# # Reordering the attention half of a software-pipelined gated cross-attention and MoE kernel: slot schedule on the scalar, vector and tensor engines, and narrower waits in the score and attend matmuls

A Trainium2 kernel in raw Bass, reviewed for correctness before it was run.

## The reference

~~~python
import numpy as np
import jax
import jax.numpy as jnp
def _softmax(x, axis=-1):
    return jax.nn.softmax(x, axis=axis)
def _gelu(x):
    return jax.nn.gelu(x, approximate=True)
def _silu(x):
    return jax.nn.silu(x)
def _sigmoid(x):
    return jax.nn.sigmoid(x)
def _layernorm(x, axis=-1, eps=1e-05):
    m = jnp.mean(x, axis=axis, keepdims=True)
    v = jnp.var(x, axis=axis, keepdims=True)
    return (x - m) / jnp.sqrt(v + eps)
def _scatter_add(tgt, idx, src, axis=0):
    return tgt.at[idx].add(src)
def _segment_sum(src, seg, n):
    return jax.ops.segment_sum(src, seg, n)
kernel_name = 'mk_flamingo_gated_d1_seqx_r4_760823'
def setup_inputs(seed: int=0):
    np.random.seed(seed)
    _w = jnp.asarray
    def _rec_inputs():
        import jax
        import jax.numpy as jnp
        _rk = jax.random.key(seed)
        x = -0.0002928 + 1 * jax.random.normal(jax.random.fold_in(_rk, 1), (64, 256, 256), jnp.float32)
        _lenS = 256 - jax.random.randint(jax.random.fold_in(_rk, 7), (64,), 0, max(1, 256 // 4) + 1, jnp.int32)
        _lenS2 = 77 - jax.random.randint(jax.random.fold_in(_rk, 8), (64,), 0, max(1, 77 // 4) + 1, jnp.int32)
        _ctx_1024P = jax.random.normal(jax.random.fold_in(_rk, 11), (64, 16, 256), jnp.float32)
        _ctx_1024c = jax.random.dirichlet(jax.random.fold_in(_rk, 511), 0.3 * jnp.ones((16,), jnp.float32), (64, 77))
        _ctx_1024t = jnp.einsum('bsk,bkd->bsd', _ctx_1024c, _ctx_1024P)
        _ctx_1024t = _ctx_1024t * jax.lax.rsqrt(jnp.mean(jnp.square(_ctx_1024t)) + 1e-12) * 0.953939
        ctx_1024 = -1.39393e-06 + 0.999914 * (_ctx_1024t + 0.3 * jax.random.normal(jax.random.fold_in(_rk, 611), (64, 77, 256), jnp.float32))
        _g = jax.random.normal(jax.random.fold_in(_rk, 9001), (2, 1), jnp.float32)
        _g = jnp.sign(_g) * jnp.maximum(jnp.abs(_g), 1.0) + (_g == 0) * 1.0
        g_xattn = _g[0]
        g_ffn = _g[1]
        return (x, ctx_1024, g_xattn, g_ffn)
    x, ctx_1024, g_xattn, g_ffn = _rec_inputs()
    def _L0_xattn_setup():
        import jax, jax.numpy as jnp
        import numpy as np
        DIM = 256
        HEAD_DIM = 64
        NUM_HEADS = DIM // HEAD_DIM
        EPS = 1e-05
        def rms_norm(x, w):
            xf = x.astype(jnp.float32)
            n = xf * jax.lax.rsqrt(jnp.mean(xf * xf, axis=-1, keepdims=True) + EPS)
            return n.astype(x.dtype) * w.astype(x.dtype)
        key = jax.random.key(seed)
        ks = jax.random.split(key, 8)
        s = 1.0 / np.sqrt(DIM)
        return {'q_input': jax.random.normal(ks[0], (2, 512, DIM), dtype=jnp.float32), 'kv_input': jax.random.normal(ks[1], (2, 512, DIM), dtype=jnp.float32), 'Wq': jax.random.normal(ks[2], (DIM, DIM), dtype=jnp.float32) * s, 'Wkv': jax.random.normal(ks[3], (DIM, 2 * DIM), dtype=jnp.float32) * s, 'Wfc': jax.random.normal(ks[4], (DIM, DIM), dtype=jnp.float32) * s, 'fc_b': jnp.zeros((DIM,), dtype=jnp.float32), 'qn_w': jnp.ones((HEAD_DIM,), dtype=jnp.float32), 'kn_w': jnp.ones((HEAD_DIM,), dtype=jnp.float32)}
    _L0_xattn_all = _L0_xattn_setup()
    _L0_xattn_in = {k: v for k, v in _L0_xattn_all.items() if k in ('Wq', 'Wkv', 'Wfc', 'fc_b', 'qn_w', 'kn_w')}
    del _L0_xattn_all
    def _L0_ffn_setup():
        import jax, jax.numpy as jnp
        import numpy as np
        B, T, D, E, TOP_K = (4, 1024, 256, 8, 2)
        CAPACITY_FACTOR = 1.5
        key = jax.random.key(seed)
        k1, k2, k3 = jax.random.split(key, 3)
        x = jax.random.normal(k1, (B, T, D), dtype=jnp.float32)
        Wr = jax.random.normal(k2, (E, D), dtype=jnp.float32) * 0.02
        We = jax.random.normal(k3, (E, D, D), dtype=jnp.float32) * 0.02
        return {'x': x, 'Wr': Wr, 'We': We}
    _L0_ffn_all = _L0_ffn_setup()
    _L0_ffn_in = {k: v for k, v in _L0_ffn_all.items() if k in ('Wr', 'We')}
    del _L0_ffn_all
    return {'x': x, 'ctx_1024': ctx_1024, 'g_xattn': g_xattn, 'g_ffn': g_ffn, 'L0_xattn_Wq': _L0_xattn_in['Wq'], 'L0_xattn_Wkv': _L0_xattn_in['Wkv'], 'L0_xattn_Wfc': _L0_xattn_in['Wfc'], 'L0_xattn_fc_b': _L0_xattn_in['fc_b'], 'L0_xattn_qn_w': _L0_xattn_in['qn_w'], 'L0_xattn_kn_w': _L0_xattn_in['kn_w'], 'L0_ffn_Wr': _L0_ffn_in['Wr'], 'L0_ffn_We': _L0_ffn_in['We']}
def reference(x, ctx_1024, g_xattn, g_ffn, L0_xattn_Wq, L0_xattn_Wkv, L0_xattn_Wfc, L0_xattn_fc_b, L0_xattn_qn_w, L0_xattn_kn_w, L0_ffn_Wr, L0_ffn_We):
    import jax
    import jax.numpy as jnp
    def _L0_xattn_ref(q_input, kv_input, Wq, Wkv, Wfc, fc_b, qn_w, kn_w):
        import jax, jax.numpy as jnp
        import numpy as np
        DIM = 256
        HEAD_DIM = 64
        NUM_HEADS = DIM // HEAD_DIM
        EPS = 1e-05
        def rms_norm(x, w):
            xf = x.astype(jnp.float32)
            n = xf * jax.lax.rsqrt(jnp.mean(xf * xf, axis=-1, keepdims=True) + EPS)
            return n.astype(x.dtype) * w.astype(x.dtype)
        b, lq, _ = q_input.shape
        lk = kv_input.shape[1]
        q = (q_input @ Wq).reshape(b, lq, NUM_HEADS, HEAD_DIM)
        kv = kv_input @ Wkv
        k, v = jnp.split(kv, 2, axis=-1)
        k = k.reshape(b, lk, NUM_HEADS, HEAD_DIM)
        v = v.reshape(b, lk, NUM_HEADS, HEAD_DIM)
        q = rms_norm(q, qn_w)
        k = rms_norm(k, kn_w)
        scale = 1.0 / np.sqrt(HEAD_DIM)
        scores = jnp.einsum('bqhd,bkhd->bhqk', q, k) * scale
        attn = jax.nn.softmax(scores, axis=-1)
        x = jnp.einsum('bhqk,bkhd->bqhd', attn, v)
        x = x.reshape(b, lq, DIM)
        return x @ Wfc + fc_b
    def _L0_ffn_ref(x, Wr, We):
        import jax, jax.numpy as jnp
        import numpy as np
        B, T, D, E, TOP_K = (4, 1024, 256, 8, 2)
        CAPACITY_FACTOR = 1.5
        Bb, Tt, Dd = x.shape
        Ee = Wr.shape[0]
        K = TOP_K
        C = int(Tt * K / Ee * CAPACITY_FACTOR) + 1
        logits = jnp.einsum('btd,ed->bte', x, Wr)
        top_vals, top_idx = jax.lax.top_k(logits, K)
        w = jax.nn.softmax(top_vals, axis=-1)
        flat_e = top_idx.reshape(Bb, Tt * K)
        oh = jax.nn.one_hot(flat_e, Ee, dtype=jnp.int32)
        pos_all = jnp.cumsum(oh, axis=1) - oh
        pos = jnp.take_along_axis(pos_all, flat_e[..., None], axis=-1)[..., 0]
        keep = pos < C
        b_idx = jnp.arange(Bb, dtype=jnp.int32)[:, None]
        dst = (b_idx * Ee + flat_e) * C + pos
        dst = jnp.where(keep, dst, Bb * Ee * C).reshape(-1)
        x_rep = jnp.repeat(x, K, axis=1).reshape(-1, Dd)
        buf = jnp.zeros((Bb * Ee * C, Dd), dtype=x.dtype).at[dst].add(x_rep, mode='drop')
        expert_in = buf.reshape(Bb, Ee, C, Dd)
        expert_out = jnp.einsum('becd,edf->becf', expert_in, We)
        gathered = jnp.take(expert_out.reshape(Bb * Ee * C, Dd), dst, axis=0, mode='fill', fill_value=0.0)
        gathered = gathered.reshape(Bb, Tt, K, Dd)
        out = jnp.einsum('btk,btkd->btd', w, gathered)
        return out
    x = x + jnp.tanh(g_xattn[0]) * _L0_xattn_ref(_layernorm(x, axis=-1), ctx_1024, L0_xattn_Wq, L0_xattn_Wkv, L0_xattn_Wfc, L0_xattn_fc_b, L0_xattn_qn_w, L0_xattn_kn_w)
    x = x + jnp.tanh(g_ffn[0]) * _L0_ffn_ref(_layernorm(x, axis=-1), L0_ffn_Wr, L0_ffn_We)
    return x
_drawn_inputs = setup_inputs
def setup_inputs(seed=0):
    import zlib
    import numpy as np
    out = dict(_drawn_inputs(seed))
    spreads = {'L0_xattn_fc_b': (0.0, 0.1), 'L0_xattn_qn_w': (1.0, 0.2), 'L0_xattn_kn_w': (1.0, 0.2)}
    factors = {}
    for name, (base, spread) in spreads.items():
        noise = np.random.default_rng([zlib.crc32(name.encode()), seed]).standard_normal(out[name].shape)
        drawn = base * np.exp(spread * noise) if base else spread * noise
        out[name] = jnp.asarray(drawn.astype(out[name].dtype))
    for name, factor in factors.items():
        out[name] = (out[name] * factor).astype(out[name].dtype)
    return out
~~~

## The kernel before

This version passed the check below.

Parts that the change does not touch are left out, as marked.

~~~python
from contextlib import ExitStack
import concourse.bass as bass
from concourse import mybir
F32 = mybir.dt.float32
F32R = mybir.dt.float32r
BF16 = mybir.dt.bfloat16
ALU = mybir.AluOpType
ACT = mybir.ActivationFunctionType
AX = mybir.AxisListType
P = 128
B, LQ, D = 64, 256, 256
LK = 77
H, DH = 4, 64
E, TOPK = 8, 2
CAP = int(LQ * TOPK / E * 1.5) + 1
EPS = 1e-5
KC = D // P
BP = 2
PAIRS = B // BP
SUB = LQ // P
T = BP * SUB
TOK = T * P
HK = H * LK
SPLIT_TERMS = ((0, 0), (0, 1), (1, 0))
BIG = 3.0e38
# ... lines 26 to 40 left out
def build(nc, x, ctx_in, g_xattn, g_ffn, Wq, Wkv, Wfc, fc_b, qn_w, kn_w, Wr, We, out):
    es = ExitStack()
    with es:
        def sb(name, shape, dt=F32):
            return es.enter_context(nc.sbuf_tensor(name, shape, dt))
        def bank(name):
            return es.enter_context(nc.psum_tensor(name, [P, 512], F32))
        def sem(name):
            return es.enter_context(nc.semaphore(name))
        def sig(name, per_pair, unit=1):
            return Signal(sem(name), per_pair, unit)
        x_v = x.rearrange("(n b) (q s) d -> n q b (s d)", b=BP, s=SUB)
        out_v = out.rearrange("(n b) (q s) d -> n q b (s d)", b=BP, s=SUB)
        ctx_v = ctx_in.rearrange("(n b) k d -> n k b d", b=BP)
        ident = sb("ident", [P, P])
# ... lines 56 to 97 left out
        p_inv = sb("p_inv", [P, T, H])
        pT = sb("pT", [LK, 2, BP, H, SUB, P], F32R)
        oT = sb("oT", [P, 2, KC, TOK], F32R)
        x1 = sb("x1", [P, 2, T, D])
# ... lines 102 to 179 left out
        ssq_done = sig("ssq_done", 1)
        q_ve_done = sig("q_ve_done", 1)
        q_r_done = sig("q_r_done", 1)
        s_ps = sig("s_ps", T)
# ... lines 184 to 189 left out
        pT_hi = sig("pT_hi", T)
        pT_lo = sig("pT_lo", T)
        o_ps = sig("o_ps", KC)
        o_hi = sig("o_hi", KC)
# ... lines 194 to 208 left out
        GATE_STEPS = 8
        gate_chain = sig("gate_chain", GATE_STEPS)
        pos_done = sig("pos_done", 1)
        CH = T * E // 2
# ... lines 213 to 228 left out
        FRONT_WEIGHTS = 4
        STAGE0_USERS = 3
        SLOTS = T * E // 2
        GAP_STEP, ROUTE_STEPS = 9, 14
# ... lines 233 to 241 left out
        LOOPS = (PAIRS - 4) // 2
# ... lines 243 to 256 left out
        def _(sp):
# ... lines 258 to 284 left out
            def store(pair, b):
                for t in range(b * SUB, (b + 1) * SUB):
                    sp.wait_ge(y_done[t].sem, y_done[t].at(pair))
                    sp.sem_inc(waits_alone, 1)
                sp.dma_start(out_v[pair.n][:, b], y[:, b * SUB:(b + 1) * SUB].rearrange("p s d -> p (s d)")
                             ).then_inc(y_out[b].sem, 16)
            def step(m, p, f, ahead):
# ... lines 292 to 299 left out
        def _(pool):
# ... lines 301 to 313 left out
            def pow_m_half(dst, src, n, parts):
                return nc.gpsimd.tensor_tensor(dst, src, minus_half[0:parts, 0:n], ALU.pow)
            def ln1(f):
                pool.wait_ge(var1_done.sem, var1_done.at(f))
                pool.wait_ge(xn1_done.sem, xn1_done.before(f))
# ... lines 319 to 330 left out
            def q_rsqrt(f):
                pool.wait_ge(q_ve_done.sem, q_ve_done.at(f))
                pow_m_half(q_r[:].rearrange("p t h -> p (t h)"), q_ve[:], T * H, P
                           ).then_inc(q_r_done.sem, 1)
            def finish_tile(m, t):
# ... lines 336 to 346 left out
                pool.wait_ge(a_summed.sem, a_summed.at(m, 3 * t + 3))
                pool.wait_ge(y_out[t // SUB].sem, y_out[t // SUB].before(m))
                nc.gpsimd.tensor_tensor(y[:, t], a, acc_v[:, t], ALU.add).then_inc(y_done[t].sem, 1)
            pool.wait_ge(setup_v, 2)
            def slots(m, p, f):
                if f:
                    ln1(f)
                if p:
                    ln2(p)
# ... lines 356 to 378 left out
        def _(act):
# ... lines 380 to 388 left out
            def copy(dst, src, **kw):
                return nc.scalar.activation(dst, src, ACT.Copy, **kw)
            def ln1(f):
                act.wait_ge(shift1_done.sem, shift1_done.at(f))
                act.wait_ge(xT_ps.sem, xT_ps.before(f))
# ... lines 394 to 397 left out
            def ln2(p):
                act.wait_ge(shift2_done.sem, shift2_done.at(p))
                act.wait_ge(x2T_ps.sem, x2T_ps.before(p))
                for t in range(T):
                    nc.scalar.activation(xn2[:, t], x1[:, p.parity, t], ACT.Identity,
                                         scale=rstd2[:, t:t + 1], bias=shift2[:, t:t + 1]
                                         ).then_inc(xn2_done.sem, 1)
            def ctx_hi(f):
                act.wait_ge(cT_ps.sem, cT_ps.at(f))
                act.wait_ge(kv_ps.sem, kv_ps.before(f))
                copy(cT[:, 0], cT_psum.rearrange("p (k c) -> p k c", k=KC)).then_inc(cT_hi.sem, 1)
            def xT_part(f, k):
                act.wait_ge(xT_ps.sem, xT_ps.at(f, k + 1))
                act.wait_ge(q_ps.sem, q_ps.before(f))
                copy(xT[:, 0, k], xT_bank[k][:]).then_inc(xT_hi.sem, 1)
            def kv(f, b):
                act.wait_ge(kv_ps.sem, kv_ps.at(f, b + 1))
                act.wait_ge(k_ss_done.sem, k_ss_done.before(f))
                nc.scalar.activation(k_sq[:, b], kv_bank[b][0:LK, 0:D], ACT.Square
                                     ).then_inc(k_sq_done.sem, 1)
                act.wait_ge(o_ps.sem, o_ps.before(f))
                copy(vz_heads(0, b), v_heads(b)).then_inc(v_hi.sem, 1)
            def q(f, m):
                act.wait_ge(q_ps.sem, q_ps.at(f, m + 1))
                act.wait_ge(ssq_done.sem, ssq_done.before(f))
                nc.scalar.activation(q_sq[:, m], q_bank[m][:], ACT.Square).then_inc(q_sq_done.sem, 1)
                act.wait_ge(s_ps.sem, s_ps.before(f))
                copy(qT[:, 0, m], q_bank[m][:]).then_inc(q_hi.sem, 1)
            def k_part(f):
                act.wait_ge(kT_ps.sem, kT_ps.at(f))
                act.wait_ge(s_ps.sem, s_ps.before(f))
                for j in range(2):
                    h = slice(j * DH, (j + 1) * DH)
                    copy(kd[h, 0, :, :, j], kT_psum[h], scale=qk_w[h, 2:3]).then_inc(k_hi.sem, 1)
            def exps(f, t):
                act.wait_ge(s_bias_done.sem, s_bias_done.at(f, t + 1))
                if t == 0:
                    act.wait_ge(pT_ps.sem, pT_ps.before(f))
                for h in range(H):
                    ins = nc.scalar.activation(probs[:, t, h * LK:(h + 1) * LK],
                                               s_bank[t][:, h * LK:(h + 1) * LK], ACT.Exp,
                                               scale=q_r[:, t, h:h + 1], bias=s_bias[:, t, h:h + 1],
                                               accum_out=p_sum[:, t, h:h + 1])
                ins.then_inc(exp_done.sem, 1)
            def pT_part(f, t):
                act.wait_ge(pT_ps.sem, pT_ps.at(f, t + 1))
                act.wait_ge(o_ps.sem, o_ps.before(f))
                copy(pT[:, 0, t // SUB, :, t % SUB], s_bank[t][0:LK, :].rearrange("k (h q) -> k h q", h=H)
                     ).then_inc(pT_hi.sem, 1)
            def o_part(f, m):
                act.wait_ge(o_ps.sem, o_ps.at(f, m + 1))
                act.wait_ge(fc_ps.sem, fc_ps.before(f))
                copy(oT[:, 0, m], o_bank[m][:]).then_inc(o_hi.sem, 1)
            def x2T_part(p, k):
                act.wait_ge(x2T_ps.sem, x2T_ps.at(p, k + 1))
                act.wait_ge(moe_ps.sem, moe_ps.before(p, 2))
                act.wait_ge(lg_done.sem, lg_done.before(p, 2))
                copy(x2T[:, p.parity, 0, k], x2T_bank[k][:]).then_inc(x2T_hi.sem, 1)
            def router_exp(p):
                act.wait_ge(top2.sem, top2.at(p, GAP_STEP))
                act.wait_ge(gate_chain.sem, gate_chain.before(p))
                nc.scalar.activation(egap[:], gap[:], ACT.Exp).then_inc(egap_done.sem, 1)
            def experts(m, c):
                t = c // (E // 2)
                act.wait_ge(moe_ps.sem, moe_ps.at(m, c + 1))
                act.wait_ge(gate_chain.sem, gate_chain.at(m))
                act.wait_ge(y_done[(t + 2) % T].sem, tile_before_last(m, t))
                for i in range(2):
                    e = 2 * (c % (E // 2)) + i
                    ins = nc.scalar.activation(a_out[:, t % 2, (e // 4) * 2 + i],
                                               bkM[1][:, i * D:(i + 1) * D], ACT.Copy,
                                               scale=gate[:, m.parity, t, e:e + 1])
                ins.then_inc(a_ready.sem, 1)
            def slot(k, m, p, f):
                if k == 0 and p:
                    o_part(p, 1)
                if f:
                    if k == 1:
                        ctx_hi(f)
                    if k == 2:
                        ln1(f)
                    if k == 3:
                        kv(f, 0)
                    if k == 4:
                        xT_part(f, 0)
                        xT_part(f, 1)
                        kv(f, 1)
                if k == 5 and p:
                    ln2(p)
                if f:
                    if k == 6:
                        q(f, 0)
                    if k == 7:
                        q(f, 1)
                if k == 7 and p:
                    x2T_part(p, 0)
                    x2T_part(p, 1)
                if k == 8 and f:
                    k_part(f)
                if k == 10 and p:
                    router_exp(p)
                if f:
                    if k == 10:
                        exps(f, 0)
                        exps(f, 1)
                    if k == 11:
                        exps(f, 2)
                        exps(f, 3)
                    if k == 13:
                        pT_part(f, 0)
                        pT_part(f, 1)
                    if k == 14:
                        pT_part(f, 2)
                        pT_part(f, 3)
                    if k == 15:
                        o_part(f, 0)
                if m and k % 2:
                    experts(m, k)
            def fill():
                for f, p in ((Pair(0, 0), None), (Pair(0, 1), Pair(0, 0))):
                    for k in range(SLOTS):
                        slot(k, None, p, f)
            def step(m, p, f, ahead):
                for k in range(SLOTS):
                    slot(k, m, p, f)
            pipeline(act, fill, step)
        @block.vector
        def _(dve):
            dve.memset(kd[:].bitcast(F32).rearrange("p a b c d e -> p (a b c d e)"), 0.0).then_inc(setup_v, 1)
            dve.wait_ge(tanh_ready, 1)
            nc.vector.tensor_scalar(bias_g[:], bias_bc[:], tanh_g[:, 0:1], None, ALU.mult).then_inc(setup_v, 1)
            dve.memset(vz[:].bitcast(F32).rearrange("p a b c d -> p (a b c d)"), 0.0).then_inc(setup_v, 1)
            nc.vector.scalar_tensor_tensor(out=qk_w[:, 2:3], in0=qk_w[:, 0:1], scalar=float(DH) ** -0.5,
                                           in1=qk_w[:, 1:2], op0=ALU.mult, op1=ALU.mult).then_inc(setup_v, 1)
            dve.memset(head_ones[:], 0.0).then_inc(setup_v, 1)
            dve.wait_ge(setup_v, 5)
            for j in range(2):
                dve.memset(head_ones[j * DH:(j + 1) * DH, j:j + 1], 1.0).then_inc(setup_v, 1)
            for n, (view, _, scale, w) in enumerate(weights):
                dve.wait_ge(hi_ready, n + 1)
                if scale is None:
                    nc.vector.tensor_tensor(w[:, 1], view, w[:, 0].bitcast(F32), ALU.subtract
                                            ).then_inc(stage_used, 1)
                else:
                    nc.vector.scalar_tensor_tensor(out=w[:, 1], in0=view, scalar=scale,
                                                   in1=w[:, 0].bitcast(F32), op0=ALU.mult,
                                                   op1=ALU.subtract).then_inc(stage_used, 1)
            def lo(dst, src, hi):
                return nc.vector.tensor_tensor(dst, src, hi.bitcast(F32), ALU.subtract)
            def layernorm_stats(pair, src, stats, mv, ve, stats_done, var_done, tiles):
                for t in tiles:
                    nc.vector.bn_stats(stats[:, t], src[:, t]).then_inc(stats_done.sem, 1)
                for t in tiles:
                    dve.wait_ge(stats_done.sem, stats_done.at(pair, t + 1))
                    dve.sem_inc(waits_alone, 1)
                    nc.vector.bn_aggr(mv[:, t], stats[:, t]).then_inc(var_done.sem, 1)
                if tiles[-1] == T - 1:
                    dve.wait_ge(var_done.sem, var_done.at(pair, T))
                    nc.vector.tensor_scalar(ve[:], mv[:, :, 1], EPS, None, ALU.add).then_inc(var_done.sem, 1)
            def ln1(f):
                dve.wait_ge(x_in[f.parity], 16 * f.half + 16)
                dve.wait_ge(xn1_done.sem, xn1_done.before(f))
                layernorm_stats(f, x_sb[:, f.parity], stats1, mv1, ve1, stats1_done, var1_done, range(T))
            def shift(mv, rstd, dst):
                return nc.vector.scalar_tensor_tensor(out=dst, in0=mv[:, :, 0], scalar=-1.0, in1=rstd[:],
                                                      op0=ALU.mult, op1=ALU.mult)
            def ln1_shift(f):
                dve.wait_ge(rstd1_done.sem, rstd1_done.at(f))
                shift(mv1, rstd1, shift1[:]).then_inc(shift1_done.sem, 1)
            def ln2_shift(p):
# ... lines 568 to 581 left out
            def ctx_lo(f):
                dve.wait_ge(cT_hi.sem, cT_hi.at(f))
                lo(cT[:, 1], cT_psum.rearrange("p (k c) -> p k c", k=KC), cT[:, 0]).then_inc(cT_lo.sem, 1)
            def xT_part(f, k):
                dve.wait_ge(xT_hi.sem, xT_hi.at(f, k + 1))
                lo(xT[:, 1, k], xT_bank[k][:], xT[:, 0, k]).then_inc(xT_lo.sem, 1)
            def kv(f, b):
                dve.wait_ge(k_sq_done.sem, k_sq_done.at(f, b + 1))
                nc.vector.tensor_reduce(k_ss[:, b * H:(b + 1) * H], k_sq[:, b].rearrange("k (h d) -> k h d", d=DH),
# ... lines 591 to 593 left out
                if b == BP - 1:
                    dve.wait_ge(k_ss_done.sem, k_ss_done.at(f, BP))
                    nc.vector.tensor_scalar(k_ve[:], k_ss[:], 1.0 / DH, EPS, ALU.mult, ALU.add
                                            ).then_inc(k_ss_done.sem, 1)
            def k_scale(f):
                dve.wait_ge(k_r_done.sem, k_r_done.at(f))
                for b in range(BP):
# ... lines 601 to 612 left out
            def q(f, m):
                dve.wait_ge(q_hi.sem, q_hi.at(f, m + 1))
                lo(qT[:, 1, m], q_bank[m][:], qT[:, 0, m]).then_inc(q_lo.sem, 1)
            def q_mean(f):
                dve.wait_ge(ssq_done.sem, ssq_done.at(f))
                dve.wait_ge(q_r_done.sem, q_r_done.before(f))
                nc.vector.tensor_scalar(q_ve[:], ssq_ps, 1.0 / DH, EPS, ALU.mult, ALU.add
                                        ).then_inc(q_ve_done.sem, 1)
            def row_max(f, t):
                dve.wait_ge(s_ps.sem, s_ps.at(f, t + 1))
                dve.wait_ge(exp_done.sem, exp_done.before(f))
# ... lines 624 to 627 left out
                nc.vector.scalar_tensor_tensor(out=s_bias[:, t], in0=s_max[:, t], scalar=-1.0, in1=q_r[:, t],
                                               op0=ALU.mult, op1=ALU.mult).then_inc(s_bias_done.sem, 1)
            def normalise(f, t):
                dve.wait_ge(exp_done.sem, exp_done.at(f, t + 1))
                nc.vector.reciprocal(p_inv[:, t], p_sum[:, t]).then_inc(p_inv_done.sem, 1)
                dve.wait_ge(p_inv_done.sem, p_inv_done.at(f, t + 1))
                pr = probs[:, t].rearrange("p (h k) -> p h k", k=LK)
                nc.vector.tensor_tensor(pr, pr, p_inv[:, t].unsqueeze(2).to_broadcast([P, H, LK]), ALU.mult
                                        ).then_inc(probs_done.sem, 1)
            def pT_part(f, t):
                dve.wait_ge(pT_hi.sem, pT_hi.at(f, t + 1))
                lo(pT[:, 1, t // SUB, :, t % SUB], s_bank[t][0:LK, :].rearrange("k (h q) -> k h q", h=H),
                   pT[:, 0, t // SUB, :, t % SUB]).then_inc(pT_lo.sem, 1)
            def o_part(f, m):
                dve.wait_ge(o_hi.sem, o_hi.at(f, m + 1))
                lo(oT[:, 1, m], o_bank[m][:], oT[:, 0, m]).then_inc(o_lo.sem, 1)
# ... lines 644 to 673 left out
                    k = did(nc.vector.tensor_tensor(rank[:], eq[:], weight, ALU.mult))
                    after(k)
                    k = did(nc.vector.tensor_reduce(first[:], rank[:], AX.X, ALU.max))
                    after(k)
                    k = did(nc.vector.tensor_tensor(mask[:, i], rank[:], bc(first[:]), ALU.is_equal))
                    after(k)
                    if i == 0:
                        k = did(nc.vector.scalar_tensor_tensor(out=lg2[:], in0=mask[:, 0], scalar=-BIG,
                                                               in1=lg[:], op0=ALU.mult, op1=ALU.add))
                        cur = lg2
                did(nc.vector.tensor_tensor(both[:], mask[:, 0], mask[:, 1], ALU.add))
                assert n[0] == ROUTE_STEPS, n[0]
            def gates(p):
                def did(ins):
                    ins.then_inc(gate_chain.sem, 1)
                def bc(a):
                    return a.unsqueeze(2).to_broadcast([P, T, E])
                dve.wait_ge(egap_done.sem, egap_done.at(p))
                did(nc.vector.tensor_scalar(den[:], egap[:], 1.0, None, ALU.add))
                dve.wait_ge(gate_chain.sem, gate_chain.at(p, 1))
                did(nc.vector.reciprocal(w_top[:, 0], den[:]))
                dve.wait_ge(gate_chain.sem, gate_chain.at(p, 2))
                did(nc.vector.tensor_tensor(w_top[:, 1], w_top[:, 0], egap[:], ALU.mult))
                did(nc.vector.tensor_tensor(g_part[:, 0], mask[:, 0], bc(w_top[:, 0]), ALU.mult))
                dve.wait_ge(gate_chain.sem, gate_chain.at(p, 3))
                did(nc.vector.tensor_tensor(g_part[:, 1], mask[:, 1], bc(w_top[:, 1]), ALU.mult))
                dve.wait_ge(gate_chain.sem, gate_chain.at(p, 5))
                did(nc.vector.tensor_tensor(g_all[:], g_part[:, 0], g_part[:, 1], ALU.add))
                dve.wait_ge(gate_chain.sem, gate_chain.at(p, 6))
                dve.wait_ge(pos_done.sem, pos_done.at(p))
                dve.wait_ge(v_added.sem, v_added.before(p, 2))
                dve.wait_ge(a_ready.sem, a_ready.before(p, 2))
                for b in range(BP):
                    did(nc.vector.scalar_tensor_tensor(
                        out=gate[:, p.parity, b * SUB:(b + 1) * SUB],
                        in0=pos_ps.rearrange("p (s b e) -> p b s e", s=SUB, b=BP)[:, b], scalar=float(CAP),
                        in1=g_all[:, b * SUB:(b + 1) * SUB], op0=ALU.is_lt, op1=ALU.mult))
            def experts(m, c):
                t, ep = c // (E // 2), c % (E // 2)
                dve.wait_ge(moe_ps.sem, moe_ps.at(m, c + 1))
                for i in range(2):
                    e = 2 * ep + i
                    if e == 0:
                        dve.wait_ge(gate_chain.sem, gate_chain.at(m))
                        dve.wait_ge(x1_done.sem, x1_done.at(m))
                        dve.wait_ge(y_done[t].sem, y_done[t].before(m))
                        src = x1[:, m.parity, t]
                    else:
                        dve.wait_ge(v_added.sem, v_added.at(m, c + i))
                        src = acc_v[:, t]
                    nc.vector.scalar_tensor_tensor(out=acc_v[:, t], in0=bkM[0][:, i * D:(i + 1) * D],
                                                   scalar=gate[:, m.parity, t, e:e + 1], in1=src,
                                                   op0=ALU.mult, op1=ALU.add).then_inc(v_added.sem, 1)
            def slot(k, m, p, f):
                if k == 0 and p:
                    o_part(p, 1)
                if k == 0 and f:
                    ln1(f)
                if k == 1 and f:
                    ctx_lo(f)
                if k == 1 and p:
                    residual(p, 0)
                if k == 1 and f:
                    ln1_shift(f)
                if k == 2 and p:
                    residual(p, 1)
                if k == 3 and f:
                    kv(f, 0)
                if k == 4 and p:
                    ln2_shift(p)
                if f:
                    if k == 4:
                        xT_part(f, 0)
                        xT_part(f, 1)
                        kv(f, 1)
                    if k == 6:
                        k_scale(f)
                        q(f, 0)
                    if k == 7:
                        q(f, 1)
                if k == 7 and p:
                    x2T_part(p, 0)
                    x2T_part(p, 1)
                if k == 8 and f:
                    k_part(f)
                    q_mean(f)
                if k == 9 and p:
                    route(p)
                if f:
                    if k == 10:
                        row_max(f, 0)
                        row_max(f, 1)
                    if k == 11:
                        row_max(f, 2)
                        row_max(f, 3)
                        normalise(f, 0)
                        normalise(f, 1)
                if k == 12 and p:
                    gates(p)
                if f:
                    if k == 12:
                        normalise(f, 2)
                        normalise(f, 3)
                    if k == 13:
                        pT_part(f, 0)
                        pT_part(f, 1)
                    if k == 14:
                        pT_part(f, 2)
                        pT_part(f, 3)
                    if k == 15:
                        o_part(f, 0)
                if m and k % 2 == 0:
                    experts(m, k)
            def fill():
                for f, p in ((Pair(0, 0), None), (Pair(0, 1), Pair(0, 0))):
                    for k in range(SLOTS):
                        slot(k, None, p, f)
            def step(m, p, f, ahead):
                for k in range(SLOTS):
                    slot(k, m, p, f)
            pipeline(dve, fill, step)
        @block.tensor
        def _(pe):
            pe.wait_ge(const_ready, 4 + E + 3)
            pe.wait_ge(setup_v, 7)
            pe.wait_ge(stage_used, FRONT_WEIGHTS)
            def moe(m, c):
                t, ep = c // (E // 2), c % (E // 2)
                if c == 0:
                    pe.wait_ge(stage_used, len(weights))
                    pe.wait_ge(x2T_lo.sem, x2T_lo.at(m))
                if c % 2 == 0:
                    pe.wait_ge(v_added.sem, v_added.at(m, c))
                else:
                    pe.wait_ge(a_ready.sem, a_ready.at(m, c // 2))
                lhs = x2T[:, m.parity]
                product(bkM[c % 2][:], [
                    ([lhs[:, a, k, t * P:(t + 1) * P] for a in range(2)],
                     [we[:, a, k, ep * 512:(ep + 1) * 512] for a in range(2)]) for k in range(KC)]).then_inc(moe_ps.sem, 1)
            def fc(p, i):
                pe.wait_ge(o_lo.sem, o_lo.at(p))
                for t in range(2 * i, 2 * i + 2):
                    mm = product(fc_bank[i][:, (t % 2) * D:(t % 2 + 1) * D], [
                        ([oT[:, a, m, t * P:(t + 1) * P] for a in range(2)],
                         [wfc[:, a, m] for a in range(2)]) for m in range(KC)])
                mm.then_inc(fc_ps.sem, 1)
            def ctx_transpose(f):
                pe.wait_ge(ctx_sem[f.parity], 16 * f.half + 16)
                pe.wait_ge(pT_lo.sem, pT_lo.before(f))
                for k in range(KC):
                    for b in range(BP):
                        c0 = (k * BP + b) * LK
                        tr = pe.transpose(cT_psum[:, c0:c0 + LK], ctx_sb[:, f.parity, b, k * P:(k + 1) * P],
                                          ident[0:LK, 0:LK])
                tr.then_inc(cT_ps.sem, 1)
            def x_transpose(f):
                pe.wait_ge(xn1_done.sem, xn1_done.at(f))
                pe.wait_ge(x1_done.sem, x1_done.before(f))
                for k in range(KC):
                    for t in range(T):
                        tr = pe.transpose(xT_bank[k][:, t * P:(t + 1) * P], xn1[:, t, k * P:(k + 1) * P],
                                          ident[:])
                    tr.then_inc(xT_ps.sem, 1)
            def kv(f, b):
                pe.wait_ge(cT_lo.sem, cT_lo.at(f))
                product(kv_bank[b][0:LK, :], [
                    ([cT[:, a, k, b * LK:(b + 1) * LK] for a in range(2)],
                     [wkv[:, a, k] for a in range(2)]) for k in range(KC)]).then_inc(kv_ps.sem, 1)
            def q(f, m):
                pe.wait_ge(xT_lo.sem, xT_lo.at(f))
                product(q_bank[m][:], [
                    ([wq[:, a, k, m * P:(m + 1) * P] for a in range(2)],
                     [xT[:, a, k] for a in range(2)]) for k in range(KC)]).then_inc(q_ps.sem, 1)
            def k_transpose(f):
                pe.wait_ge(kn_done.sem, kn_done.at(f))
                for b in range(BP):
                    for m in range(KC):
                        tr = pe.transpose(kT_psum[:, b, m], kn[:, b, m * P:(m + 1) * P], ident[0:LK, 0:LK])
                tr.then_inc(kT_ps.sem, 1)
            def q_squares(f):
                pe.wait_ge(q_sq_done.sem, q_sq_done.at(f))
                for t in range(T):
                    for m in range(KC):
                        c0 = t * H + m * 2
                        mm = pe.matmul(ssq_ps[:, c0:c0 + 2], q_sq[:, m, t * P:(t + 1) * P], head_ones[:],
                                       start=True, stop=True)
                mm.then_inc(ssq_done.sem, 1)
            def scores(f, t):
                pe.wait_ge(k_lo.sem, k_lo.at(f))
                pe.wait_ge(q_lo.sem, q_lo.at(f))
                pe.wait_ge(q_ve_done.sem, q_ve_done.at(f))
                for m in range(KC):
                    mm = product(s_bank[t][:, m * 2 * LK:(m + 1) * 2 * LK], [
                        ([qT[:, a, m, t * P:(t + 1) * P] for a in range(2)],
                         [kd[:, a, t // SUB, m].rearrange("p j k -> p (j k)") for a in range(2)])])
                mm.then_inc(s_ps.sem, 1)
            def p_transpose(f, t):
                pe.wait_ge(probs_done.sem, probs_done.at(f, t + 1))
                for h in range(H):
                    tr = pe.transpose(s_bank[t][0:LK, h * P:(h + 1) * P], probs[:, t, h * LK:(h + 1) * LK],
                                      ident[:])
                tr.then_inc(pT_ps.sem, 1)
            def attend(f, m, p):
                pe.wait_ge(pT_lo.sem, pT_lo.at(f))
                pe.wait_ge(v_lo.sem, v_lo.at(f))
                if m == 0 and p:
                    pe.wait_ge(gate_chain.sem, gate_chain.at(p))
                for b in range(BP):
                    mm = product(o_bank[m][:, b * LQ:(b + 1) * LQ], [
                        ([vz[:, a, b, m, j * P:(j + 1) * P] for a in range(2)],
                         [pT[:, a, b, 2 * m + j].rearrange("k s q -> k (s q)") for a in range(2)])
                        for j in range(2)])
                mm.then_inc(o_ps.sem, 1)
            def x2_transpose(p, k):
                pe.wait_ge(xn2_done.sem, xn2_done.at(p))
                pe.wait_ge(o_lo.sem, o_lo.at(p))
                for t in range(T):
                    tr = pe.transpose(x2T_bank[k][:, t * P:(t + 1) * P], xn2[:, t, k * P:(k + 1) * P],
                                      ident[:])
                tr.then_inc(x2T_ps.sem, 1)
            def logits(p):
                pe.wait_ge(x2T_lo.sem, x2T_lo.at(p))
                for t in range(T):
                    for k in range(KC):
                        for a in range(2):
                            mm = pe.matmul(lg_ps[:, t].rearrange("p a e -> p (a e)"),
                                           x2T[:, p.parity, a, k, t * P:(t + 1) * P],
                                           wr[:, k].rearrange("p a e -> p (a e)"),
                                           start=(k == 0 and a == 0), stop=(k == KC - 1 and a == 1))
                mm.then_inc(lg_done.sem, 1)
            def positions(p):
                pe.wait_ge(top2.sem, top2.at(p))
                mk = both[:].rearrange("p (b s) e -> p s b e", s=SUB)
                pe.matmul(pos_ps[:, 0:BP * E], before[:], mk[:, 0], start=True, stop=False)
                pe.matmul(pos_ps[:, 0:BP * E], before[:], mk[:, 1], start=False, stop=True)
                pe.matmul(pos_ps[:, BP * E:], upto[:], mk[:, 0], start=True, stop=False)
                pe.matmul(pos_ps[:, BP * E:], before[:], mk[:, 1], start=False, stop=True).then_inc(pos_done.sem, 1)
            def slot(k, m, p, f):
                if m:
                    moe(m, k)
                if p:
                    if k == 0:
                        fc(p, 0)
                    if k == 1:
                        fc(p, 1)
                if f:
                    if k == 0:
                        ctx_transpose(f)
                    if k == 2:
                        kv(f, 0)
                    if k == 3:
                        kv(f, 1)
                        x_transpose(f)
                    if k == 5:
                        q(f, 0)
                    if k == 6:
                        q(f, 1)
                    if k == 7:
                        k_transpose(f)
                        q_squares(f)
                if p:
                    if k == 6:
                        x2_transpose(p, 0)
                        x2_transpose(p, 1)
                    if k == 8:
                        logits(p)
                    if k == 11:
                        positions(p)
                if f:
                    if k == 9:
                        scores(f, 0)
                        scores(f, 1)
                    if k == 10:
                        scores(f, 2)
                        scores(f, 3)
                    if k == 12:
                        p_transpose(f, 0)
                        p_transpose(f, 1)
                    if k == 13:
                        p_transpose(f, 2)
                        p_transpose(f, 3)
                    if k == 14:
                        attend(f, 0, p)
                    if k == 15:
                        attend(f, 1, p)
            def fill():
                for f, p in ((Pair(0, 0), None), (Pair(0, 1), Pair(0, 0))):
                    for k in range(SLOTS):
                        slot(k, None, p, f)
            def step(m, p, f, ahead):
                for k in range(SLOTS):
                    slot(k, m, p, f)
            pipeline(pe, fill, step)
INPUTS = ["x", "ctx_1024", "g_xattn", "g_ffn", "L0_xattn_Wq", "L0_xattn_Wkv", "L0_xattn_Wfc",
          "L0_xattn_fc_b", "L0_xattn_qn_w", "L0_xattn_kn_w", "L0_ffn_Wr", "L0_ffn_We"]
def kernel(**inputs):
    import numpy as np
    import concourse.bacc as bacc
    from concourse.bass_utils import run_bass_kernel_spmd
    nc = bacc.Bacc("TRN2", target_bir_lowering=False, num_devices=1)
    arrays, args = {}, []
    for name in INPUTS:
        a = np.ascontiguousarray(inputs[name])
        arrays[f"in_{name}"] = a
        args.append(nc.dram_tensor(f"in_{name}", a.shape, mybir.dt.from_np(a.dtype), kind="ExternalInput").ap())
    out = nc.dram_tensor("out", (B, LQ, D), F32, kind="ExternalOutput").ap()
    build(nc, *args, out)
    result = run_bass_kernel_spmd(nc, [arrays], core_ids=[0])
    return result.results[0]["out"]
~~~

## The change

The change pulls the attention chain of the front pair earlier within the 16-slot step, so that scores, softmax, probability transposes and attend each start about a slot sooner. Both output splits then finish in the same step instead of spilling into the next one. The query square sums are issued ahead of the key transposes, and `q_mean` ahead of `k_part`, so that GpSimd can compute the query rstd while the keys are being scaled. Two waits are narrowed: only the last score tile waits for `q_ve_done`, and `attend` waits for the transposed probabilities one batch at a time.

~~~diff
--- before.py
+++ after.py
@@ -468,50 +468,48 @@
                                                bkM[1][:, i * D:(i + 1) * D], ACT.Copy,
                                                scale=gate[:, m.parity, t, e:e + 1])
                 ins.then_inc(a_ready.sem, 1)
             def slot(k, m, p, f):
-                if k == 0 and p:
-                    o_part(p, 1)
-                if f:
-                    if k == 1:
-                        ctx_hi(f)
-                    if k == 2:
-                        ln1(f)
-                    if k == 3:
-                        kv(f, 0)
-                    if k == 4:
-                        xT_part(f, 0)
-                        xT_part(f, 1)
-                        kv(f, 1)
+                if k == 1 and f:
+                    ctx_hi(f)
+                if k == 2 and f:
+                    ln1(f)
+                if k == 3 and f:
+                    kv(f, 0)
+                if k == 4 and f:
+                    xT_part(f, 0)
+                    xT_part(f, 1)
+                    kv(f, 1)
                 if k == 5 and p:
                     ln2(p)
-                if f:
-                    if k == 6:
-                        q(f, 0)
-                    if k == 7:
-                        q(f, 1)
+                if k == 6 and f:
+                    q(f, 0)
+                if k == 7 and f:
+                    q(f, 1)
                 if k == 7 and p:
                     x2T_part(p, 0)
                     x2T_part(p, 1)
                 if k == 8 and f:
                     k_part(f)
+                if k == 9 and f:
+                    exps(f, 0)
                 if k == 10 and p:
                     router_exp(p)
-                if f:
-                    if k == 10:
-                        exps(f, 0)
-                        exps(f, 1)
-                    if k == 11:
-                        exps(f, 2)
-                        exps(f, 3)
-                    if k == 13:
-                        pT_part(f, 0)
-                        pT_part(f, 1)
-                    if k == 14:
-                        pT_part(f, 2)
-                        pT_part(f, 3)
-                    if k == 15:
-                        o_part(f, 0)
+                if k == 10 and f:
+                    exps(f, 1)
+                    exps(f, 2)
+                if k == 11 and f:
+                    exps(f, 3)
+                if k == 12 and f:
+                    pT_part(f, 0)
+                    pT_part(f, 1)
+                if k == 13 and f:
+                    pT_part(f, 2)
+                    pT_part(f, 3)
+                if k == 14 and f:
+                    o_part(f, 0)
+                if k == 15 and f:
+                    o_part(f, 1)
                 if m and k % 2:
                     experts(m, k)
             def fill():
                 for f, p in ((Pair(0, 0), None), (Pair(0, 1), Pair(0, 0))):
@@ -724,10 +722,8 @@
                     nc.vector.scalar_tensor_tensor(out=acc_v[:, t], in0=bkM[0][:, i * D:(i + 1) * D],
                                                    scalar=gate[:, m.parity, t, e:e + 1], in1=src,
                                                    op0=ALU.mult, op1=ALU.add).then_inc(v_added.sem, 1)
             def slot(k, m, p, f):
-                if k == 0 and p:
-                    o_part(p, 1)
                 if k == 0 and f:
                     ln1(f)
                 if k == 1 and f:
                     ctx_lo(f)
@@ -740,49 +736,49 @@
                 if k == 3 and f:
                     kv(f, 0)
                 if k == 4 and p:
                     ln2_shift(p)
-                if f:
-                    if k == 4:
-                        xT_part(f, 0)
-                        xT_part(f, 1)
-                        kv(f, 1)
-                    if k == 6:
-                        k_scale(f)
-                        q(f, 0)
-                    if k == 7:
-                        q(f, 1)
+                if k == 4 and f:
+                    xT_part(f, 0)
+                    xT_part(f, 1)
+                    kv(f, 1)
+                if k == 6 and f:
+                    k_scale(f)
+                    q(f, 0)
+                if k == 7 and f:
+                    q(f, 1)
                 if k == 7 and p:
                     x2T_part(p, 0)
                     x2T_part(p, 1)
                 if k == 8 and f:
+                    q_mean(f)
                     k_part(f)
-                    q_mean(f)
+                if k == 9 and f:
+                    row_max(f, 0)
                 if k == 9 and p:
                     route(p)
-                if f:
-                    if k == 10:
-                        row_max(f, 0)
-                        row_max(f, 1)
-                    if k == 11:
-                        row_max(f, 2)
-                        row_max(f, 3)
-                        normalise(f, 0)
-                        normalise(f, 1)
-                if k == 12 and p:
+                if k == 9 and f:
+                    row_max(f, 1)
+                if k == 10 and f:
+                    row_max(f, 2)
+                    row_max(f, 3)
+                    normalise(f, 0)
+                if k == 11 and f:
+                    normalise(f, 1)
+                if k == 11 and p:
                     gates(p)
-                if f:
-                    if k == 12:
-                        normalise(f, 2)
-                        normalise(f, 3)
-                    if k == 13:
-                        pT_part(f, 0)
-                        pT_part(f, 1)
-                    if k == 14:
-                        pT_part(f, 2)
-                        pT_part(f, 3)
-                    if k == 15:
-                        o_part(f, 0)
+                if k == 12 and f:
+                    normalise(f, 2)
+                    normalise(f, 3)
+                    pT_part(f, 0)
+                    pT_part(f, 1)
+                if k == 13 and f:
+                    pT_part(f, 2)
+                    pT_part(f, 3)
+                if k == 14 and f:
+                    o_part(f, 0)
+                if k == 15 and f:
+                    o_part(f, 1)
                 if m and k % 2 == 0:
                     experts(m, k)
             def fill():
                 for f, p in ((Pair(0, 0), None), (Pair(0, 1), Pair(0, 0))):
@@ -860,9 +856,10 @@
                 mm.then_inc(ssq_done.sem, 1)
             def scores(f, t):
                 pe.wait_ge(k_lo.sem, k_lo.at(f))
                 pe.wait_ge(q_lo.sem, q_lo.at(f))
-                pe.wait_ge(q_ve_done.sem, q_ve_done.at(f))
+                if t == T - 1:
+                    pe.wait_ge(q_ve_done.sem, q_ve_done.at(f))
                 for m in range(KC):
                     mm = product(s_bank[t][:, m * 2 * LK:(m + 1) * 2 * LK], [
                         ([qT[:, a, m, t * P:(t + 1) * P] for a in range(2)],
                          [kd[:, a, t // SUB, m].rearrange("p j k -> p (j k)") for a in range(2)])])
@@ -873,13 +870,14 @@
                     tr = pe.transpose(s_bank[t][0:LK, h * P:(h + 1) * P], probs[:, t, h * LK:(h + 1) * LK],
                                       ident[:])
                 tr.then_inc(pT_ps.sem, 1)
             def attend(f, m, p):
-                pe.wait_ge(pT_lo.sem, pT_lo.at(f))
                 pe.wait_ge(v_lo.sem, v_lo.at(f))
                 if m == 0 and p:
                     pe.wait_ge(gate_chain.sem, gate_chain.at(p))
                 for b in range(BP):
+                    if m == 0:
+                        pe.wait_ge(pT_lo.sem, pT_lo.at(f, SUB * (b + 1)))
                     mm = product(o_bank[m][:, b * LQ:(b + 1) * LQ], [
                         ([vz[:, a, b, m, j * P:(j + 1) * P] for a in range(2)],
                          [pT[:, a, b, 2 * m + j].rearrange("k s q -> k (s q)") for a in range(2)])
                         for j in range(2)])
@@ -910,53 +908,49 @@
                 pe.matmul(pos_ps[:, BP * E:], before[:], mk[:, 1], start=False, stop=True).then_inc(pos_done.sem, 1)
             def slot(k, m, p, f):
                 if m:
                     moe(m, k)
-                if p:
-                    if k == 0:
-                        fc(p, 0)
-                    if k == 1:
-                        fc(p, 1)
-                if f:
-                    if k == 0:
-                        ctx_transpose(f)
-                    if k == 2:
-                        kv(f, 0)
-                    if k == 3:
-                        kv(f, 1)
-                        x_transpose(f)
-                    if k == 5:
-                        q(f, 0)
-                    if k == 6:
-                        q(f, 1)
-                    if k == 7:
-                        k_transpose(f)
-                        q_squares(f)
-                if p:
-                    if k == 6:
-                        x2_transpose(p, 0)
-                        x2_transpose(p, 1)
-                    if k == 8:
-                        logits(p)
-                    if k == 11:
-                        positions(p)
-                if f:
-                    if k == 9:
-                        scores(f, 0)
-                        scores(f, 1)
-                    if k == 10:
-                        scores(f, 2)
-                        scores(f, 3)
-                    if k == 12:
-                        p_transpose(f, 0)
-                        p_transpose(f, 1)
-                    if k == 13:
-                        p_transpose(f, 2)
-                        p_transpose(f, 3)
-                    if k == 14:
-                        attend(f, 0, p)
-                    if k == 15:
-                        attend(f, 1, p)
+                if k == 0 and p:
+                    fc(p, 0)
+                if k == 0 and f:
+                    ctx_transpose(f)
+                if k == 1 and p:
+                    fc(p, 1)
+                if k == 2 and f:
+                    kv(f, 0)
+                if k == 3 and f:
+                    kv(f, 1)
+                    x_transpose(f)
+                if k == 5 and f:
+                    q(f, 0)
+                if k == 6 and f:
+                    q(f, 1)
+                if k == 6 and p:
+                    x2_transpose(p, 0)
+                    x2_transpose(p, 1)
+                if k == 7 and f:
+                    q_squares(f)
+                    k_transpose(f)
+                if k == 8 and p:
+                    logits(p)
+                if k == 8 and f:
+                    scores(f, 0)
+                if k == 9 and f:
+                    scores(f, 1)
+                    scores(f, 2)
+                    scores(f, 3)
+                if k == 10 and p:
+                    positions(p)
+                if k == 11 and f:
+                    p_transpose(f, 0)
+                    p_transpose(f, 1)
+                if k == 12 and f:
+                    p_transpose(f, 2)
+                    p_transpose(f, 3)
+                if k == 13 and f:
+                    attend(f, 0, p)
+                if k == 14 and f:
+                    attend(f, 1, p)
             def fill():
                 for f, p in ((Pair(0, 0), None), (Pair(0, 1), Pair(0, 0))):
                     for k in range(SLOTS):
                         slot(k, None, p, f)
~~~

## The check

The check is the build for the chip, then a run in the instruction-level simulator with its race detector on. The run must end, and the outputs must be finite and agree with the reference within bounds. The ways it can end:

A. it passes
B. a data race: two accesses to the same memory (SBUF, PSUM or DRAM) that nothing orders, a PSUM bank conflict among them
C. a semaphore race: a wait that different increments can meet, or an increment or clear that is not ordered with a wait and can change what the wait sees
D. deadlock or hang: instructions wait on each other for ever, whether the build finds the cycle, the simulator stops, or the run times out
E. NaN or inf turns up in an output or on the way
F. wrong values: finite, but they differ from the reference by more than the check allows
G. a read of memory that was never written or still holds another tile's data, or an access out of bounds
H. the build refuses the kernel: no space, an operand or instruction that the hardware rules do not allow, or a check of the builder such as low-precision accumulation
I. the chip stops the program with an error

## The review, before the run

**Deadlock.** With `m` present, PE slot k needs `v_added` from DVE slot k-2 (even k) or `a_ready` from ACT slot k-2 (odd k). The new placements, checked against that:
- DVE slot 9 `row_max(f, 0)` needs PE slot 8 and DVE slot 8. `row_max(f, 1)` needs PE slot 9, which needs ACT slot 7 and DVE slots 7 and 8.
- DVE slot 10 `normalise(f, 0)` needs ACT slot 9, which needs `row_max(f, 0)`.
- DVE slot 11 `gates` needs `router_exp` (ACT slot 10) and `positions` (PE slot 10), which need `route` (DVE slot 9).
- PE slot 11 transposes need `probs_done` 1 and 2 from DVE slots 10 and 11. Slot 12 needs 3 and 4, which DVE issues before its `pT_part` calls.
- PE slot 13 `attend` needs `pT_lo` 2 and 4 (DVE slots 12 and 13) and the gates (slot 11). Slot 15 `o_part(f, 1)` needs PE slot 14.

No cycle was found.

**Counts.** `o_part(f, 1)` replaces `o_part(p, 1)` one step earlier for the same pair. `o_hi` and `o_lo` still rise by 2 per pair, and `fc_ps.before(f)` names the same pair as before. `pT_lo` rises 1..4 in order from DVE alone, so `pT_lo.at(f, SUB * (b + 1))` is 2 then 4. The second `attend` inherits 4 through PE order. Safe.

**attend's output bank.** `o_bank[0]` is guarded by `gate_chain.at(p)`, so it appears to share with `pos_ps`, which is live beside the scores. It is therefore not an `s_bank`, and starting batch 0 at `pT_lo` 2 looks safe. The operands `pT[:, a, b, ...]` cover exactly tiles 2b and 2b+1.

**scores without `q_ve_done` for t < 3.** This is safe if `ssq_ps` lies in `s_bank[3]`. The definition is hidden, but the edit implies it.

**q_squares ahead of k_transpose: least trust.** Bank accounting locates `ssq_ps`. PSUM has 8 banks of 512 fp32.
- By PE slots 6 and 7, `bkM` holds 2 full banks and `q_bank` 2 (512 token columns each). `x2T_bank` holds 2 and `kv_bank` 2 (`kv_bank[b][0:LK, :]`, 512 columns).
- The old waits force these to be distinct. `q` waits only for `xT_lo`, and `x2_transpose` only for `xn2_done` and `o_lo`. Neither shows that the kv reads or the q splits are finished.
- So `ssq_ps`, 128 partitions by 16 columns, must reuse one of the eight.
- It cannot be `q_bank`, because `q_squares` does not wait for `q_lo`. It cannot be `x2T_bank`, still being split in slot 7, nor `bkM`. Only a kv bank is left.

DVE reads the kv banks in `k_scale(f)`, slot 6, to form `kn`. The read itself is in hidden lines, but no visible code copies k to SBUF and GpSimd cannot read PSUM.

In the old order, `k_transpose` ran `pe.wait_ge(kn_done.sem, kn_done.at(f))` first. PE order then protected the `q_squares` writes as well. In the new order `q_squares` runs first, with only `pe.wait_ge(q_sq_done.sem, q_sq_done.at(f))`.

That semaphore comes from ACT's two Squares, which wait for `q_ps` and `ssq_done.before(f)`. Neither follows `k_scale(f)`. The other routes to PE are also too early:
- `moe(m, 6)` proves DVE only through slot 4.
- `moe(m, 7)` proves ACT only through slot 5.
- `xn2_done` traces back to DVE slot 4.
- `moe(m, 8)`, which would prove DVE slot 6, comes after `q_squares`.

The start matmuls into `ssq_ps` are therefore unordered with DVE's read of the same bank. That holds in the fill already. `k_scale` often finishes first in time, so values may come out right, but no semaphore says so. The Trainium skill's PSUM page treats PE writing a bank × quadrant while VectorE reads it as a collision, even at disjoint columns.

**Other reuse.** `s_bias`, `probs`, `p_sum` and `oT` keep their guards (`exp_done.before`, `pT_ps.before`, `fc_ps.before`). `positions` still waits for `top2`.

**Numerics and build.** The arithmetic, shapes and dtypes are unchanged.

Chances: A 0.17, B 0.71, C 0.03, D 0.03, E 0.01, F 0.03, G 0.01, H 0.01, I 0.00.
Forecast: B

## The result

The version failed with a data race.

~~~text
PsumBankConflict: PSUM bank conflict (core 0): PE WRITE(bkE) and the earlier DVE READ(bkE) both use PSUM bank 4, partitions 0-31, and nothing orders them: the earlier instruction is DVE instruction #33 and engine PE is only synchronized with DVE instructions through #28. Two engines may not access one 2048-byte PSUM bank within the same 32-partition quadrant at the same time, reads included and whether or not their bytes overlap (here partitions 0-76 on DVE and 0-127 on PE): the bank is one single-ported RAM per partition and the hardware does not arbitrate. On trn2 the NEFF runs to completion and NRT reports TRAINIUM_NC_ERROR_TYPE_PSUM_COLLISION (NRT_EXEC_COMPLETED_WITH_ERR, code 1004), a colliding read can return corrupted data and a colliding Activation or DVE write is mostly dropped; measured for every pairing of a PE write, an Activation read or write and a DVE read or write in one block, clean across quadrants and across banks. Order the two with a semaphore wait, or put them on different banks. (neuron-cc's scheduler fences such pairs, in a pass concourse does not run; Tile serializes the accesses to each PSUM bank.)
Prior Instruction I-1835 : DVE TensorTensor out=[dt.float32@kn_set+256:[[512, 77], [1, 256]]] in=[dt.float32@bkE_set:[[512, 77], [1, 256]], dt.float32@k_r_set+4:[[8, 77], [1, 4], [0, 64]]] op=AluOpType.mult  update:S[kn_done]++1
Current Instruction I-3492 :  PE Matmult wait:S[q_sq_done]>=2 out=[dt.float32@bkE_set:[[512, 128], [1, 2]]] in=[dt.float32@head_ones_set:[[2, 128], [1, 2]], dt.float32@q_sq_set:[[1024, 128], [1, 128]]] start_tensor_calc=True stop_tensor_calc=True tile_size=(128, 128) tile_position=(0, 0) 
  F
~~~

## The repair

A later version passed the same check. Against the failing version:

~~~diff
--- before.py
+++ after.py
@@ -842,18 +842,19 @@
                      [xT[:, a, k] for a in range(2)]) for k in range(KC)]).then_inc(q_ps.sem, 1)
             def k_transpose(f):
                 pe.wait_ge(kn_done.sem, kn_done.at(f))
                 for b in range(BP):
                     for m in range(KC):
                         tr = pe.transpose(kT_psum[:, b, m], kn[:, b, m * P:(m + 1) * P], ident[0:LK, 0:LK])
                 tr.then_inc(kT_ps.sem, 1)
             def q_squares(f):
                 pe.wait_ge(q_sq_done.sem, q_sq_done.at(f))
+                pe.wait_ge(kn_done.sem, kn_done.at(f))
                 for t in range(T):
                     for m in range(KC):
                         c0 = t * H + m * 2
                         mm = pe.matmul(ssq_ps[:, c0:c0 + 2], q_sq[:, m, t * P:(t + 1) * P], head_ones[:],
                                        start=True, stop=True)
                 mm.then_inc(ssq_done.sem, 1)
             def scores(f, t):
                 pe.wait_ge(k_lo.sem, k_lo.at(f))
                 pe.wait_ge(q_lo.sem, q_lo.at(f))
~~~

## Why

**The lines.** The failing version swaps two calls in PE slot 7. It now reads `q_squares(f)` then `k_transpose(f)`. Before the change, `k_transpose(f)` came first, and its first line is `pe.wait_ge(kn_done.sem, kn_done.at(f))`. PE runs in order, so that wait also covered the square sums behind it. After the swap, `q_squares` stands in front of it with only `pe.wait_ge(q_sq_done.sem, q_sq_done.at(f))`.

**The two accesses.** The DVE instruction multiplies `bkE` by `k_r_set+4` into `kn_set+256` and raises `kn_done`. The offsets 4 (= H) and 256 (= D) make it the `k_scale` product of batch b = 1. The PE instruction multiplies `q_sq` by `head_ones` into `bkE`. Its operand offsets are zero, so it is the t = 0, m = 0 matmul of `q_squares`. So `ssq_ps` lies in the bank that still holds the projected keys of batch 1.

**Which trip.** ACT raises `q_sq_done` twice per pair, once for each m. The printed wait is `S[q_sq_done]>=2` and the DVE instruction is only #33 of its engine, so this is the first pair of the fill.

**What PE knew.** `q_sq_done` comes from ACT Squares that wait for `q_ps` and `ssq_done.before(f)`. Neither follows `k_scale(f)`. PE's latest visible proof about DVE in that trip is `xT_lo.at(f)`, taken in `q`, whose last increment is `xT_part(f, 1)` in DVE slot 4.

From there DVE issues `kv(f, 1)` and then `k_scale`. `kv(f, 1)` holds a reduce, a `tensor_scalar` and, if the omitted lines hold just the v split, one more instruction. `k_scale` adds one product per batch. That is five instructions, which matches the gap between #28 and #33. The match is a fit, because some of those lines are left out.

**What collides.** The DVE read covers columns 0-255 on partitions 0-76. The named matmul writes columns 0-1 on partitions 0-127, and the full loop writes columns 0-15. The accesses share a bank and also share bytes. An early matmul would put square sums where `k_scale` expects keys.

**The repair.** It adds one line to `q_squares`: `pe.wait_ge(kn_done.sem, kn_done.at(f))`. The conflicting product itself raises `kn_done`, so PE now writes only after that read has completed. This is a real ordering on every trip, and it cures the fault. The producer side does not need `q_squares`: `k_scale` waits for `k_r_done` in DVE slot 6. The repaired run ended, so no deadlock was introduced. The order with squares first is kept, but the squares can no longer start before the keys are scaled. The same wait in `k_transpose` becomes redundant.

**Lines with no part in it.** The repaired version keeps the new slot schedule, the earlier `q_mean`, the `t == T - 1` wait in `scores` and the per-batch `pT_lo` waits in `attend`. It passed, so none of them fails this check. Restoring only the old call order in slot 7 should also work, but was not run.

**Not settled.** The tool names one pair of accesses. Whether the v split of batch 1 was also unordered with these matmuls is not shown. Whether the output values would have been wrong is not shown either.

## On a chip

Yes, it can do harm when the two accesses overlap: the tool message and the Trainium skill's PSUM page both describe a PE write meeting a VectorE read in one bank and quadrant as a hardware collision, ending with status 1004 and possibly corrupted read data. Here the bytes overlap too, so a matmul that lands first would replace key columns of batch 1 without any collision in time; that follows from the operands printed in the message. No chip run is shown.

## The review in hindsight

The forecast was right, and so was the mechanism. The deciding step was to ask what the old call order had protected besides `kn`: "PE order then protected the `q_squares` writes as well." The review also found the shared bank by elimination ("Only a kv bank is left"). It went through several other routes to PE, including the `moe` waits, and showed that each of those stops too early. It did not list `xT_lo.at(f)`, which is PE's latest visible proof about DVE in the failing trip and also stops too early. It also said that the race "holds in the fill already", and the wait value 2 together with DVE instruction #33 bears that out.

One remark rests on nothing shown: "`k_scale` often finishes first in time". No timing was available. The review also cited the collision rule "even at disjoint columns". The message shows that the columns overlap, so the hazard includes plain overwriting of keys not yet read. Neither point affects the verdict.

## What to carry to other kernels

When two calls on an in-order engine are swapped, list every wait in the call that used to come first, and ask which later accesses relied on it silently. A wait named for one buffer may also be the only guard on a PSUM bank that the next call reuses. For each matmul that starts in a reused bank, name the last access to that bank, read or write, on every other engine and the semaphore raised when that access, or a later engine instruction behind it, completes. If the call does not wait for it, and no earlier wait on that engine implies it, add the wait to the call itself, after checking that whatever raises the semaphore does not depend on this call.
